# Moving the per-row normalisation of the rows sent to the experts from GpSimd to ScalarE, with a new shift vector and re-timed semaphore counts

A Trainium2 kernel in raw Bass, reviewed for correctness before it was run.

## The reference

~~~python
import numpy as np
import jax
import jax.numpy as jnp
def _softmax(x, axis=-1):
    return jax.nn.softmax(x, axis=axis)
def _gelu(x):
    return jax.nn.gelu(x, approximate=True)
def _silu(x):
    return jax.nn.silu(x)
def _sigmoid(x):
    return jax.nn.sigmoid(x)
def _layernorm(x, axis=-1, eps=1e-05):
    m = jnp.mean(x, axis=axis, keepdims=True)
    v = jnp.var(x, axis=axis, keepdims=True)
    return (x - m) / jnp.sqrt(v + eps)
def _scatter_add(tgt, idx, src, axis=0):
    return tgt.at[idx].add(src)
def _segment_sum(src, seg, n):
    return jax.ops.segment_sum(src, seg, n)
kernel_name = 'mk_seq_postln_d1_jaxref_r8_889007'
def setup_inputs(seed: int=0):
    np.random.seed(seed)
    _w = jnp.asarray
    def _L0_attn_setup():
        import jax, jax.numpy as jnp
        import numpy as np
        D_MODEL = 128
        N_HEADS = 16
        LAMBDA = 0.5
        EPS = 1e-09
        key = jax.random.key(seed)
        ks = jax.random.split(key, 5)
        B, L, D = (2, 256, D_MODEL)
        scale = 1.0 / np.sqrt(D)
        return {'x': jax.random.normal(ks[0], (B, L, D), dtype=jnp.float32), 'Wq': jax.random.normal(ks[1], (D, D), dtype=jnp.float32) * scale, 'bq': jnp.zeros((D,), dtype=jnp.float32), 'Wk': jax.random.normal(ks[2], (D, D), dtype=jnp.float32) * scale, 'bk': jnp.zeros((D,), dtype=jnp.float32), 'Wv': jax.random.normal(ks[3], (D, D), dtype=jnp.float32) * scale, 'bv': jnp.zeros((D,), dtype=jnp.float32), 'Wo': jax.random.normal(ks[4], (D, D), dtype=jnp.float32) * scale, 'bo': jnp.zeros((D,), dtype=jnp.float32)}
    _L0_attn_in = _L0_attn_setup()
    def _L0_ffn_setup():
        import jax, jax.numpy as jnp
        import numpy as np
        JITTER_EPS = 0.01
        def phi_routing(logits, jitter_eps=JITTER_EPS):
            m, sel = jax.lax.top_k(logits, 2)
            T, E = logits.shape
            m1 = m[:, :1]
            factor1 = jnp.maximum(jnp.abs(logits), m1)
            mask1 = (m1 - logits) / factor1 > 2.0 * jitter_eps
            p1 = jax.nn.softmax(jnp.where(mask1, -jnp.inf, logits), axis=-1)
            mult1 = jnp.take_along_axis(p1, sel[:, :1], axis=-1)
            m2 = m[:, 1:2]
            factor2 = jnp.maximum(jnp.abs(logits), m2)
            mask2 = (m2 - logits) / factor2 > 2.0 * jitter_eps
            drop_top1 = jnp.arange(E)[None, :] == sel[:, :1]
            p2 = jax.nn.softmax(jnp.where(mask2 | drop_top1, -jnp.inf, logits), axis=-1)
            mult2 = jnp.take_along_axis(p2, sel[:, 1:2], axis=-1)
            return (jnp.concatenate([mult1, mult2], axis=-1), sel)
        key = jax.random.key(seed)
        k = jax.random.split(key, 5)
        B, S, H, F, E = (1, 64, 128, 512, 8)
        return {'hidden_states': jax.random.normal(k[0], (B, S, H), jnp.float32), 'gate_w': jax.random.normal(k[1], (E, H), jnp.float32) * 0.02, 'w1': jax.random.normal(k[2], (E, F, H), jnp.float32) * 0.02, 'w2': jax.random.normal(k[3], (E, H, F), jnp.float32) * 0.02, 'w3': jax.random.normal(k[4], (E, F, H), jnp.float32) * 0.02}
    _L0_ffn_in = _L0_ffn_setup()
    _d = {'L0_attn_x': _L0_attn_in['x'], 'L0_attn_Wq': _L0_attn_in['Wq'], 'L0_attn_bq': _L0_attn_in['bq'], 'L0_attn_Wk': _L0_attn_in['Wk'], 'L0_attn_bk': _L0_attn_in['bk'], 'L0_attn_Wv': _L0_attn_in['Wv'], 'L0_attn_bv': _L0_attn_in['bv'], 'L0_attn_Wo': _L0_attn_in['Wo'], 'L0_attn_bo': _L0_attn_in['bo'], 'L0_ffn_gate_w': _L0_ffn_in['gate_w'], 'L0_ffn_w1': _L0_ffn_in['w1'], 'L0_ffn_w2': _L0_ffn_in['w2'], 'L0_ffn_w3': _L0_ffn_in['w3']}
    _x0 = _d['L0_attn_x']
    _d['L0_attn_x'] = jax.random.normal(jax.random.fold_in(jax.random.key(seed), 1), (16, 512, 128), dtype=_x0.dtype)
    del _x0
    return _d
def reference(L0_attn_x, L0_attn_Wq, L0_attn_bq, L0_attn_Wk, L0_attn_bk, L0_attn_Wv, L0_attn_bv, L0_attn_Wo, L0_attn_bo, L0_ffn_gate_w, L0_ffn_w1, L0_ffn_w2, L0_ffn_w3):
    def _L0_attn_ref(x, Wq, bq, Wk, bk, Wv, bv, Wo, bo):
        import jax, jax.numpy as jnp
        import numpy as np
        D_MODEL = 128
        N_HEADS = 16
        LAMBDA = 0.5
        EPS = 1e-09
        B, L, D = x.shape
        H = N_HEADS
        dk = D // H
        def heads(y):
            return y.reshape(B, L, H, dk).transpose(0, 2, 1, 3)
        Q = heads(x @ Wq.T + bq)
        K = heads(x @ Wk.T + bk)
        V = heads(x @ Wv.T + bv)
        scores = jnp.einsum('bhqd,bhkd->bhqk', Q, K) / jnp.sqrt(jnp.float32(dk))
        probs = jax.nn.softmax(scores, axis=-1)
        intervened = probs.at[:, :, :, 0].set(0.0)
        denom = jnp.clip(intervened.sum(axis=-1, keepdims=True), 1e-09, None)
        intervened = intervened / denom
        combined = probs + LAMBDA * (intervened - probs)
        attn_out = jnp.einsum('bhqk,bhkd->bhqd', combined, V)
        attn_out = attn_out.transpose(0, 2, 1, 3).reshape(B, L, D)
        return attn_out @ Wo.T + bo
    def _L0_ffn_ref(hidden_states, gate_w, w1, w2, w3):
        import jax, jax.numpy as jnp
        import numpy as np
        JITTER_EPS = 0.01
        def phi_routing(logits, jitter_eps=JITTER_EPS):
            m, sel = jax.lax.top_k(logits, 2)
            T, E = logits.shape
            m1 = m[:, :1]
            factor1 = jnp.maximum(jnp.abs(logits), m1)
            mask1 = (m1 - logits) / factor1 > 2.0 * jitter_eps
            p1 = jax.nn.softmax(jnp.where(mask1, -jnp.inf, logits), axis=-1)
            mult1 = jnp.take_along_axis(p1, sel[:, :1], axis=-1)
            m2 = m[:, 1:2]
            factor2 = jnp.maximum(jnp.abs(logits), m2)
            mask2 = (m2 - logits) / factor2 > 2.0 * jitter_eps
            drop_top1 = jnp.arange(E)[None, :] == sel[:, :1]
            p2 = jax.nn.softmax(jnp.where(mask2 | drop_top1, -jnp.inf, logits), axis=-1)
            mult2 = jnp.take_along_axis(p2, sel[:, 1:2], axis=-1)
            return (jnp.concatenate([mult1, mult2], axis=-1), sel)
        B, S, H = hidden_states.shape
        E = w1.shape[0]
        x = hidden_states.reshape(-1, H)
        logits = x @ gate_w.T
        routing_weights, selected = phi_routing(logits)
        T = x.shape[0]
        wte = jnp.zeros((T, E), x.dtype).at[jnp.arange(T)[:, None], selected].add(routing_weights)
        out = jnp.zeros_like(x)
        for e in range(E):
            h = jax.nn.silu(x @ w1[e].T) * (x @ w3[e].T)
            out = out + wte[:, e:e + 1] * (h @ w2[e].T)
        return out.reshape(B, S, H)
    x = L0_attn_x
    x = _layernorm(x + _L0_attn_ref(x, L0_attn_Wq, L0_attn_bq, L0_attn_Wk, L0_attn_bk, L0_attn_Wv, L0_attn_bv, L0_attn_Wo, L0_attn_bo), axis=-1)
    x = _layernorm(x + _L0_ffn_ref(x, L0_ffn_gate_w, L0_ffn_w1, L0_ffn_w2, L0_ffn_w3), axis=-1)
    return x
_drawn_inputs = setup_inputs
def setup_inputs(seed=0):
    import zlib
    import numpy as np
    out = dict(_drawn_inputs(seed))
    spreads = {'L0_attn_bq': (0.0, 0.756),
     'L0_attn_bk': (0.0, 0.8),
     'L0_attn_bv': (0.0, 0.1),
     'L0_attn_bo': (0.0, 0.1)}
    factors = {'L0_ffn_gate_w': 3.968, 'L0_ffn_w1': 3.481, 'L0_ffn_w2': 3.463, 'L0_ffn_w3': 3.464}
    for name, (base, spread) in spreads.items():
        noise = np.random.default_rng([zlib.crc32(name.encode()), seed]).standard_normal(out[name].shape)
        drawn = base * np.exp(spread * noise) if base else spread * noise
        out[name] = jnp.asarray(drawn.astype(out[name].dtype))
    for name, factor in factors.items():
        out[name] = (out[name] * factor).astype(out[name].dtype)
    return out
~~~

## The kernel before

This version passed the check below.

Parts that the change does not touch are left out, as marked.

~~~python
from contextlib import ExitStack
import numpy as np
import concourse.bass as bass
from concourse import mybir
P = 128
NB, L, D = 16, 512, 128
NH = 16
DK = D // NH
NT = NB * L
QC = L // P
HG = 4
NG = NH // HG
VW = 32
PARTS = 3
KR = PARTS * PARTS * DK
KPLANES = 2 * PARTS
MB = 3
MR = 2
E, F = 8, 512
FC = F // P
HALVES = 2
TK = HALVES * P
REGION = NT + TK
FULL = 2 * NT // TK - (E - 1)
TILES = FULL + (2 * NT - FULL * TK) // P + E - 1
ROUTED = NB - 3
FIRST = 2 * ROUTED * L // TK - (E - 1)
ROW = 132
SKIP = 1 << 20
IDLE = 24
EPS = 1e-5
JITTER2 = 0.02
SCALE = float(1.0 / np.sqrt(np.float32(DK)))
BIG = 3.0e38
def layer(nc, xT, x, wqT, wkT, wvT, woT, bq, bk, bv, bo, gateT, w1T, w3T, w2T, out):
    f32, bf16, i32 = mybir.dt.float32, mybir.dt.bfloat16, mybir.dt.int32
    ALU, ACT, AXX = mybir.AluOpType, mybir.ActivationFunctionType, mybir.AxisListType.X
    q_parts_d = nc.dram_tensor("q_parts_d", [2, PARTS, DK, NH * L], bf16).ap()
    k_parts_d = nc.dram_tensor("k_parts_d", [2, KPLANES, DK, NH * L], bf16).ap()
    y_d = nc.dram_tensor("y_d", [2 * NT, D], f32).ap()
    rows_d = nc.dram_tensor("rows_d", [E * REGION + E * TK, ROW], f32).ap()
# ... lines 42 to 45 left out
    with ctx:
        def sb(name, shape, dt=f32):
            return ctx.enter_context(nc.sbuf_tensor(name + "_sb", shape, dt))
        def sem(name):
            return ctx.enter_context(nc.semaphore(name))
        regions = [sb(f"region{n}", [P, E * F]) for n in range(4)]
        QS = [regions[n][:, :].bitcast(bf16).rearrange("p (h q) -> p h q", h=NH) for n in (0, 1)]
        KS = [regions[n][:, :].bitcast(bf16).rearrange("p (h q) -> p h q", h=NH) for n in (2, 3)]
        W1, W3, W2 = regions[0], regions[2], regions[1]
        pt_flat = [sb(f"probs{n}", [P, HG * QC * L]) for n in range(2)]
        PT = [t[:, :].rearrange("p (j c q) -> p j c q", j=HG, c=QC) for t in pt_flat]
# ... lines 57 to 71 left out
        QM, KM = ([t[:, n, :] for n in range(MB)] for t in maxima_sb)
        full = [sb(f"full_{n}", [P, L]) for n in "qk"]
        qk_parts = [sb(f"{n}_parts", [P, PARTS, L], bf16) for n in "qk"]
        VE = [sb(f"values{n}", [P, QC, NH, VW]) for n in range(2)]
        notkey0 = sb("notkey0", [P, 1])
        warm = sb("warm", [P, 1])
        rowmax = [sb(f"rowmax{n}", [P, HG * QC]) for n in range(2)]
        negmax = [sb(f"negmax{n}", [HG * QC, P]) for n in range(2)]
        negmax_parts = [sb(f"negmax_parts{n}", [HG * QC, MR, P], bf16) for n in range(2)]
        TN = sb("TN", [P, NG, L // VW, VW])
        recips = sb("recips", [P, 3, NG * QC * HG])
        T1, T2 = (sb(n, [P, NG, L // VW, DK]) for n in ("T1", "T2"))
        attn = sb("attn", [P, L // VW, NG, DK])
        attnT = sb("attnT", [D, L])
        attn_out = sb("attn_out", [P, QC, D + E])
        ysum = sb("ysum", [P, QC, D])
        stats = sb("stats", [P, QC, 6])
        meanvar = sb("meanvar", [P, QC, 2])
        minushalf, rstd = (sb(n, [P, QC]) for n in ("minushalf", "rstd"))
        LL = sb("logits", [P, 2, QC, E])
        rev = sb("rev", [P, QC, E])
        eoff = sb("eoff", [P, E])
        top = sb("top", [P, 2, QC])
        mags = sb("magnitudes", [P, QC, E])
        rank = sb("rank", [P, QC])
        H = sb("H", [P, 2, QC, E])
        Hs = sb("Hs", [P, QC, E])
        place = sb("place", [P, QC, E])
        dist = sb("dist", [P, 2, QC, E])
        absl = sb("absl", [P, QC, E])
        factor = sb("factor", [P, 2, QC, E])
        kept = sb("kept", [P, 2, QC, E])
        expd = sb("expd", [P, 2, QC, E])
        wsum = sb("wsum", [P, 2, QC])
# ... lines 106 to 109 left out
        XE = [sb(f"sent{n}", [P, QC, 2, ROW]) for n in range(2)]
        padrow = sb("padrow", [P, ROW])
        f_meanvar = sb("final_meanvar", [P, 2, QC, 2])
        f_vareps, f_negmean, f_rstd, f_shift = (sb(f"final_{n}", [P, 2, QC])
                                                for n in ("vareps", "negmean", "rstd", "shift"))
        f_stats = sb("final_stats", [P, 2, QC, 6])
        partition = sb("partition", [P, 1])
# ... lines 117 to 119 left out
        def table(words):
            first = table_at[0]
            table_at[0] += words
            return table_words[:, first:table_at[0]]
        expert, row0, woff, tile_step = (table(TILES) for n in range(4))
        cnt, tiles, cum, taken, move, upto, start = (table(E) for n in range(7))
# ... lines 126 to 128 left out
        def psum(name, banks):
            return ctx.enter_context(nc.psum_tensor(name, [P, banks, L], f32))
# ... lines 131 to 135 left out
        RING, YRING = 6, 3
        values_flat = VE[0][:, :, :, :].rearrange("p c h v -> p (c h v)")
        XG = [values_flat[:, n * HALVES * ROW:(n + 1) * HALVES * ROW].rearrange("p (w r) -> p w r", w=HALVES)
              for n in range(RING)]
        parts_flat = [t[:, :, :].rearrange("p t q -> p (t q)").bitcast(f32) for t in qk_parts]
        XGT = [parts_flat[1][:, n * TK:(n + 1) * TK] for n in range(2)]
        XB = [QM[0].bitcast(f32), QM[1].bitcast(f32),
              values_flat[:, RING * HALVES * ROW:RING * HALVES * ROW + TK], parts_flat[1][:, 2 * TK:3 * TK]]
        BRING = len(XB)
        at = 0
        SG = [carve(0, at + n * FC * TK, FC * TK).rearrange("p (c q) -> p c q", c=FC) for n in range(2)]
        at += 2 * FC * TK
        HH = [carve(0, at + n * FC * TK, FC * TK).rearrange("p (c q) -> p c q", c=FC) for n in range(2)]
        at += 2 * FC * TK
        YO = [carve(0, at + n * TK, TK).rearrange("p (w d) -> p w d", w=HALVES) for n in range(YRING)]
        W1T, W3T = ([t[:, :] for t in ts] for ts in (xT_sb, full))
        up_ps, lin_ps = (mx_ps[:, 2 * n:2 * n + 2, :].rearrange("p k (c q) -> p (k c) q", q=TK) for n in range(2))
        xgt_ps, y_ps = ring_ps[0][:, 0, :], ring_ps[1][:, 0, :]
        def tile_by_expert(first, last):
            words = (last - first) * E
            return [parts_flat[0][0:1, n * words:(n + 1) * words].rearrange("p (t e) -> p t e", e=E) for n in range(2)]
        FRING, RRING = 6, 4
# ... lines 158 to 160 left out
        RES = [carve3(2 * FRING + n) for n in range(RRING)]
# ... lines 162 to 201 left out
        UNITS, STEPS = NB * NG, 2 * QC
        PERIODS = range(-3 * NG, NB * NG)
        def is_unit(u):
            return 0 <= u < UNITS
        def is_seq(b):
            return 0 <= b < NB
        BEHIND = {(0, 3): ("k1", 2), (1, 3): ("v0", 1), (1, 5): ("v1", 1), (1, 7): ("px", -2),
                  (2, 5): ("wo0", -1), (2, 7): ("wo1", -1), (3, 3): ("q0", 3), (3, 5): ("q1", 3), (3, 7): ("k0", 3)}
        ONCE = {(-2 * NG, 4): ("gc", 0), (-2 * NG + 1, 0): ("gw", 0)}
        ROUTE = {(0, 0): range(0, 3), (0, 2): range(3, 6), (0, 4): range(6, 9), (1, 0): range(9, 10), (1, 4): range(10, 13),
# ... lines 212 to 230 left out
        TAIL_RING = {(1, 1): ("px", NB - 2), (5, 0): ("wo0", NB - 1), (5, 1): ("wo1", NB - 1),
                     (15, 1): ("px", NB - 1)}
        TAIL = ring_count
# ... lines 234 to 278 left out
        SPARE, SENT = 16, 16 * 2 * QC
        NORM, LN, RT, SENT_STEPS, OFFS = 8, 2 * QC, 20, QC + 3, QC + 1
        block = ctx.enter_context(nc.Block())
        @block.sync
        def _(sp):
# ... lines 284 to 382 left out
            load_x(NB - 1)
            sp.wait_ge(s_scattered, SPARE + SENT * ROUTED)
            sp.wait_ge(s_tab_done, 1)
            sp.wait_ge(s_pv_ready, UNITS - NG)
# ... lines 387 to 405 left out
            for t in range(TILES):
# ... lines 407 to 410 left out
                elif t == FIRST:
                    sp.wait_ge(s_scattered, SPARE + SENT * NB)
                    sp.wait_ge(s_pad, 16 * E)
                    sp.wait_ge(s_tab_done, 3)
# ... lines 415 to 440 left out
        def _(pe):
            def ring_bank(*what):
                n = ring_at[what]
                if n >= 3:
                    pe.wait_ge(s_ring_done, n - 2 if n < TAIL else n)
                return bank_of(n)
            def maxima(u, c):
# ... lines 448 to 619 left out
        def _(act):
            for dst, src in ((bq_sb, bq), (bk_sb, bk)):
                nc.scalar.dma_start(dst[:, :], src).then_inc(s_biases_qk, 16)
            act.wait_ge(s_pool_const, 1)
            nc.scalar.activation(warm[:, :], ones[:, 0:1], ACT.Identity).then_inc(s_warm, 1)
            act.wait_ge(s_biases_qk, 16 * 2)
            def ring_bank(*what):
                act.wait_ge(s_ring_ready, ring_at[what] + 1)
                return bank_of(ring_at[what])
            def exp_chunk(u, i):
                if i == 0 and u >= 2:
                    act.wait_ge(s_pv_ready, u - 1)
                nc.scalar.activation(PT[u % 2][:, i // QC, i % QC, :], ring_bank("st", u, i),
                                     ACT.Exp, scale=SCALE).then_inc(s_ring_done, 1)
            def negmax_rows(u):
                if u >= 2:
                    act.wait_ge(s_m_split, u - 1)
                nc.scalar.activation(negmax[u % 2][:, :], ring_bank("mT", u)[0:HG * QC, 0:P], ACT.Copy)\
                  .then_inc(s_ring_done, 1)
            def behind(name, b):
                if name == "gc":
                    act.wait_ge(s_weights, s_weights_last)
                    nc.scalar.activation(wog_sb[:, 0:D], wo_sb[:, :], ACT.Copy, scale=0.5).then_inc(s_woh, 1)
                bank = ring_bank(name, b)
                if name in ("q0", "q1", "k0", "k1"):
                    which = int(name[0] == "k")
                    if b > 0:
                        act.wait_ge(*split_done(b - 1, which))
                    done = nc.scalar.activation(full[which][:, half(name)], bank[:, 0:L // 2], ACT.Identity,
                                                bias=(bq_sb, bk_sb)[which][:, 0:1])
                elif name == "gc":
                    nc.scalar.activation(wvg_sb[:, D:D + E], bank[:, 0:E], ACT.Copy)
                    done = nc.scalar.activation(ysum[:, 0:2, :], bank[:, P:3 * P].rearrange("p (n d) -> p n d", n=2), ACT.Copy)
                elif name == "gw":
                    nc.scalar.activation(wog_sb[:, D:D + E], bank[:, 0:E], ACT.Copy)
                    done = nc.scalar.activation(bog_sb[:, :], bank[:, E:2 * E], ACT.Copy)
                elif name in ("v0", "v1"):
                    chunks = slice(QC // 2 * int(name[1:]), QC // 2 * (int(name[1:]) + 1))
                    if b == 0:
                        act.wait_ge(s_const_dve, 10)
                    if b >= 2:
                        act.wait_ge(s_pv_ready, NG * (b - 1))
                    if b >= 3:
                        act.wait_ge(s_pre, 2 * (b - 2))
                    rows = bank[:, 0:QC // 2 * (D + E)].rearrange("p (c d) -> p c d", c=QC // 2)
                    nc.scalar.activation(xgate[b % 3][:, chunks, :], rows[:, :, D:D + E], ACT.Copy)
                    done = nc.scalar.activation(VE[b % 2][:, chunks, :, DK:2 * DK],
                                                rows[:, :, 0:D].rearrange("p c (h d) -> p c h d", h=NH), ACT.Copy)
                elif name in ("wo0", "wo1"):
                    chunks = slice(QC // 2 * int(name[2:]), QC // 2 * (int(name[2:]) + 1))
                    if b > 0:
                        act.wait_ge(s_ysum, b)
                        act.wait_ge(s_pre, 2 * b)
                    done = nc.scalar.activation(attn_out[:, chunks, :], bank[:, 0:QC // 2 * (D + E)]
                                                .rearrange("p (c d) -> p c d", c=QC // 2), ACT.Copy)
# ... lines 675 to 678 left out
            def load_first_queries(u):
                act.wait_ge(*stored(0, 0))
                act.wait_ge(s_ones, 1)
                if u < MB:
                    for j in range(HG):
                        nc.scalar.dma_start(maxima_rows(QM, u, j), maxima_queries(u, j)).then_inc(maxima_in(u)[0], 16)
                nc.scalar.dma_start(score_rows(QS[0], u), score_queries(0, u)).then_inc(qk_loaded(u)[0], 16)
            def magnitudes(b):
                act.wait_ge(s_logits, b + 1)
                if b > 0:
                    act.wait_ge(s_rt, RT * b)
                nc.scalar.activation(mags[:, :, :], LL[:, 0, :, :], ACT.Abs).then_inc(s_mags, 1)
            def routing_exp(b):
                act.wait_ge(s_rt, RT * b + 8)
                nc.scalar.activation(expd[:, :, :, :], dist[:, :, :, :], ACT.Exp, scale=-1.0).then_inc(s_expd, 1)
            for p in PERIODS:
                b, g = divmod(p, NG)
                for k in range(STEPS):
                    if is_unit(p):
                        exp_chunk(p, 2 * k)
                        exp_chunk(p, 2 * k + 1)
                    if k == 1 and is_unit(p + 1):
                        negmax_rows(p + 1)
                    if (p, k) in ONCE:
                        behind(*ONCE[p, k])
                        if ONCE[p, k] == ("gw", 0):
                            for u in (0, 1):
                                load_first_queries(u)
                    if (g, k) in BEHIND:
                        name, off = BEHIND[g, k]
                        if is_seq(b + off):
                            behind(name, b + off)
                            if (name, b + off) == ("v1", 0):
                                for u in (2, 3):
                                    load_first_queries(u)
                    if (g, k) == (0, 2) and is_seq(b - 2):
                        magnitudes(b - 2)
                    if (g, k) == (0, 6) and is_seq(b - 2):
                        routing_exp(b - 2)
            def copy_weights(t):
                if t >= 2:
                    act.wait_ge(s_lin, t - 1)
                if t == FIRST:
                    act.wait_ge(s_tab_done, 3)
                expert = act.value_load(woff_i[0:1, t:t + 1], min_val=0, max_val=(E - 1) * F)
                for to, held in ((W1T, W1), (W3T, W3)):
                    nc.scalar.activation(to[t % 2], held[:, bass.ds(expert, F)], ACT.Copy, scale=2.0)\
                      .then_inc(s_w_copied, 1)
            def small_tile_in(t):
                act.wait_ge(s_xgt_ready, t - FULL + 1)
                n = P * halves(t)
                nc.scalar.activation(XGT[t % 2][:, 0:n], xgt_ps[:, TK * (t % 2):TK * (t % 2) + n], ACT.Copy)\
                  .then_inc(s_xgt, 1)
            act.wait_ge(s_tab_done, 1)
            act.wait_ge(s_w13, 16 * 2 * NG)
            act.wait_ge(*split_done(NB - 1, 1))
            copy_weights(0)
            for t in range(TILES):
                if is_tile(t + 1):
                    copy_weights(t + 1)
                act.wait_ge(s_up, t + 1)
                if t == 0:
                    act.wait_ge(s_pv_ready, UNITS - 1)
                n = P * halves(t)
                nc.scalar.activation(SG[t % 2][:, :, 0:n], up_ps[:, :, 0:n], ACT.Silu).then_inc(s_silu, 1)
                if FULL <= t + 1 < TILES:
                    small_tile_in(t + 1)
                if t in (0, 10):
                    magnitudes(NB - 2 if t == 0 else NB - 1)
                if t in (1, 13):
                    routing_exp(NB - 2 if t == 1 else NB - 1)
                for place in range(2):
                    if (t, place) in TAIL_RING:
                        behind(*TAIL_RING[t, place])
            for b in range(NB):
                act.wait_ge(s_f_rstd, 3 * (b + 1))
                if b >= RRING:
                    act.wait_ge(s_f_stored[b % RRING], 16 * (b // RRING))
                for c in range(QC):
                    last = nc.scalar.activation(RES[b % RRING][:, c, :], sum_ps[b % 4][:, P * c:P * (c + 1)], ACT.Identity,
                                                scale=f_rstd[:, b % 2, c:c + 1], bias=f_shift[:, b % 2, c:c + 1])
                last.then_inc(s_f_norm, 1)
        @block.vector
        def _(dve):
            V = nc.vector
# ... lines 764 to 770 left out
            def clear(n):
# ... lines 772 to 774 left out
                cst(V.tensor_scalar(VE[n][:, 0, :, 2 * DK + 1], VE[n][:, 0, :, 2 * DK + 1], notkey0[:, 0:1],
                                    None, ALU.mult))
                cst(V.memset(XE[n][:, :, :, :], 0.0))
            dve.wait_ge(s_const, 1)
            clear(0)
# ... lines 780 to 782 left out
            dve.wait_ge(s_k0_step, 1)
            V.tensor_tensor(exact[:, :], exact[:, :], parts[:, 0, :], ALU.subtract).then_inc(s_k0_step, 1)
            dve.wait_ge(s_k0_step, 2)
            V.tensor_copy(parts[:, 1, :], exact[:, :]).then_inc(s_k0_step, 1)
            dve.wait_ge(s_k0_step, 3)
            V.tensor_tensor(parts[:, 2, :], exact[:, :], parts[:, 1, :], ALU.subtract).then_inc(s_k0_split, 1)
            V.memset(regions[3][64:P, :], two_ones).then_inc(s_ones, 1)
            clear(1)
            def maxima(u, c):
                n = QC * u + c
                if c == 0 and u >= 2:
                    dve.wait_ge(s_ring_ready, ring_at["mT", u - 2] + 1)
                dve.wait_ge(s_mx_ready, n + 1)
                V.tensor_reduce(rowmax[u % 2][:, :].rearrange("p (j c) -> p j c", c=QC)[:, :, c], mx_ps[:, :, :], axis=AXX,
                                op=ALU.max, negate=True).then_inc(s_mx_done, 1)
            def sums_by_query(u):
                b, g = divmod(u, NG)
                if g == 0 and b > 0:
                    dve.wait_ge(s_norm, NORM * (b - 1) + 7)
                dve.wait_ge(s_pv_ready, u + 1)
                V.transpose(TN[:, g, :, :].rearrange("p c v -> p (c v)"), acc_ps[:, 0, :]).then_inc(s_acc_drained, 1)
            SUMS = TN[:, :, :, :].rearrange("p g c v -> p (g c) v")
            def second_sums(b):
                dve.wait_ge(s_acc_drained, NG * (b + 1))
                dve.wait_ge(s_norm, NORM * b)
                V.scalar_tensor_tensor(out=recips[:, 1, :], in0=SUMS[:, :, 2 * DK], scalar=1e-9, in1=SUMS[:, :, 2 * DK + 1],
                                       op0=ALU.mult, op1=ALU.max).then_inc(s_norm, 1)
            def reciprocals(b):
                dve.wait_ge(s_norm, NORM * b + 2)
                V.reciprocal(recips[:, 0, :], recips[:, 0, :]).then_inc(s_norm, 1)
            def attn_to_rows(b):
                dve.wait_ge(s_norm, NORM * (b + 1))
                if b > 0:
                    dve.wait_ge(s_ring_ready, ring_at["wo1", b - 1] + 1)
                V.transpose(attnT[:, :], attn[:, :, :, :].rearrange("p c g d -> p (c g d)")).then_inc(s_at, 1)
            def ln_stats(b, chunks):
                dve.wait_ge(s_ysum, b + 1)
                for c in chunks:
                    V.bn_stats(stats[:, c, :], ysum[:, c, :]).then_inc(s_ln, 1)
            def ln_moments(b, chunks):
                if b > 0:
                    dve.wait_ge(s_sent_step, SENT_STEPS * (b - 1) + QC)
                for c in chunks:
                    dve.wait_ge(s_ln, LN * b + c + QC)
                    V.bn_aggr(meanvar[:, c, :], stats[:, c, :]).then_inc(s_ln, 1)
            H1, H2 = H[:, 0, :, :], H[:, 1, :, :]
            L1, L2 = LL[:, 0, :, :], LL[:, 1, :, :]
            def per_chunk(x):
                return x.unsqueeze(2).to_broadcast([P, QC, E])
            def per_choice(x):
                return x.unsqueeze(1).to_broadcast([P, 2, QC, E])
            def route(rb, step):
                par = rb % 2
                def rt(n):
                    dve.wait_ge(s_rt, RT * rb + n)
                if step in (0, 6):
                    if step == 0:
# ... lines 840 to 843 left out
                elif step in (1, 7):
                    rt(step)
                    s = step // 6
                    done = V.scalar_tensor_tensor(out=dist[:, s, :, :], in0=LL[:, s, :, :], scalar=-1.0,
                                                  in1=per_chunk(top[:, s, :]), op0=ALU.mult, op1=ALU.add)
                elif step in (2, 8):
                    rt(step)
                    done = V.scalar_tensor_tensor(out=absl[:, :, :], in0=dist[:, step // 6, :, :], scalar=0.0,
                                                  in1=rev[:, :, :], op0=ALU.is_equal, op1=ALU.mult)
                elif step in (3, 9):
                    rt(step)
                    done = V.tensor_reduce(rank[:, :], absl[:, :, :], axis=AXX, op=ALU.max)
                elif step in (4, 10):
                    rt(step)
                    done = V.tensor_tensor(H1 if step == 4 else H2, absl[:, :, :], per_chunk(rank[:, :]), ALU.is_equal)
                elif step == 5:
                    rt(step)
                    done = V.scalar_tensor_tensor(out=L2, in0=H1, scalar=-BIG, in1=L1, op0=ALU.mult, op1=ALU.add)
                elif step == 11:
                    rt(step)
# ... lines 864 to 868 left out
                elif step == 13:
                    rt(step)
                    done = V.scalar_tensor_tensor(out=kept[:, :, :, :], in0=factor[:, :, :, :], scalar=JITTER2,
                                                  in1=dist[:, :, :, :], op0=ALU.mult, op1=ALU.is_ge)
                elif step == 14:
                    rt(step)
                    dve.wait_ge(s_expd, rb + 1)
                    done = V.tensor_tensor(factor[:, :, :, :], kept[:, :, :, :], expd[:, :, :, :], ALU.mult)
                elif step == 15:
                    rt(step)
                    done = V.tensor_reduce(wsum[:, :, :], factor[:, :, :, :], axis=AXX, op=ALU.add)
                elif step == 16:
                    rt(step)
                    if is_seq(rb - 2):
                        dve.wait_ge(s_scattered, SPARE + SENT * (rb - 1))
                    done = V.reciprocal(XE[par][:, :, :, D + 1].rearrange("p c s -> p s c"), wsum[:, :, :])
                elif step == 17:
                    dve.wait_ge(s_offs, OFFS * (rb + 1))
                    done = V.tensor_tensor(place[:, :, :], prefix[:, 0, :, :], offs[:, 0:QC, :], ALU.add)
                elif step == 18:
                    rt(step)
                    done = V.tensor_tensor(factor[:, :, :, :], H[:, :, :, :], per_choice(place[:, :, :]), ALU.mult)
                elif step == 19:
                    rt(step)
# ... lines 893 to 899 left out
            def whole_tiles(n, rows):
                tb(V.tensor_copy(tabi[:, :], n))
                tb(V.tensor_scalar(tabi[:, :], tabi[:, :], rows.bit_length() - 1, None, ALU.logical_shift_right))
                tb(V.tensor_copy(tiles, tabi[:, :]))
            def running_sum():
# ... lines 905 to 909 left out
                tb(V.tensor_tensor(cum, of[:, E:2 * E], of[:, E - 4:2 * E - 4], ALU.add))
            def tile_places(first, last):
                ge, gn = tile_by_expert(first, last)
                which = slice(first, last)
# ... lines 914 to 923 left out
                tb(V.tensor_reduce(no, gn, axis=AXX, op=ALU.add))
            def tile_rows(first, last, rows):
                which = slice(first, last)
                no = tile_step[:, 0:last - first]
# ... lines 928 to 1081 left out
        def _(pool):
            G = nc.gpsimd
# ... lines 1084 to 1100 left out
            cst(G.iota(partition[:, :], pattern=[[0, 1]], base=0, channel_multiplier=1,
                       allow_small_or_imprecise_dtypes=True))
            cst(G.tensor_scalar(notkey0[:, :], partition[:, :], 0.0, None, ALU.is_gt))
            cst(G.iota(dest[:, :, :], pattern=[[NT, 2], [P, QC]], base=0, channel_multiplier=1,
                       allow_small_or_imprecise_dtypes=True))
# ... lines 1106 to 1110 left out
            def split_negmax(u):
# ... lines 1112 to 1116 left out
                G.tensor_tensor(negmax_parts[u % 2][:, 1, :], negmax[u % 2][:, :], negmax_parts[u % 2][:, 0, :],
                                ALU.subtract).then_inc(s_m_split, 1)
            def split_qk(b, which):
                n = split_no(b, which)
# ... lines 1121 to 1125 left out
                pool.wait_ge(s_split_step, 3 * n + 1)
                G.tensor_tensor(exact[:, :], exact[:, :], parts[:, 0, :], ALU.subtract).then_inc(s_split_step, 1)
                pool.wait_ge(s_split_step, 3 * n + 2)
                G.tensor_copy(parts[:, 1, :], exact[:, :]).then_inc(s_split_step, 1)
                pool.wait_ge(s_split_step, 3 * n + 3)
                G.tensor_tensor(parts[:, 2, :], exact[:, :], parts[:, 1, :], ALU.subtract).then_inc(s_split, 1)
            def values_without_key0(b):
                VEb = VE[b % 2]
# ... lines 1134 to 1139 left out
                pool.wait_ge(s_v_step, 3 * b + 1)
                G.tensor_scalar(VEb[:, 0, :, DK:2 * DK], VEb[:, 0, :, 0:DK], notkey0[:, 0:1], None,
                                ALU.mult).then_inc(s_v_step, 1)
                G.tensor_copy(VEb[:, 1:QC, :, DK:2 * DK], VEb[:, 1:QC, :, 0:DK]).then_inc(s_v_step, 1)
            SUMS = TN[:, :, :, :].rearrange("p g c v -> p (g c) v")
            z = SUMS[:, :, 2 * DK]
            product, second, inverse2 = (recips[:, n, :] for n in range(3))
            def product_of_sums(b):
                pool.wait_ge(s_norm, NORM * b + 1)
                G.tensor_tensor(product, second, z, ALU.mult).then_inc(s_norm, 1)
            def normalise(b):
                def by_head(t):
# ... lines 1152 to 1154 left out
                pool.wait_ge(s_norm, NORM * b + 3)
                G.tensor_tensor(inverse2, product, z, ALU.mult).then_inc(s_norm, 1)
                pool.wait_ge(s_norm, NORM * b + 4)
                G.tensor_tensor(product, product, second, ALU.mult).then_inc(s_norm, 1)
                G.tensor_tensor(by_head(T2), SUMS[:, :, DK:2 * DK], per_head(2), ALU.mult).then_inc(s_norm, 1)
                pool.wait_ge(s_norm, NORM * b + 6)
                G.tensor_tensor(by_head(T1), SUMS[:, :, 0:DK], per_head(0), ALU.mult).then_inc(s_norm, 1)
                pool.wait_ge(s_norm, NORM * b + 7)
                if b > 0:
# ... lines 1164 to 1169 left out
                    pool.wait_ge(s_weights, s_weights_last)
                G.tensor_tensor(x_sb[:, :, :], x_sb[:, :, :],
                                bo_sb[:, :].unsqueeze(1).to_broadcast([P, QC, D]), ALU.add).then_inc(s_xb, 1)
            def residual(b):
                pool.wait_ge(s_ring_done, ring_at["wo1", b] + 1)
                if b > 0:
                    pool.wait_ge(s_logits, b)
                G.tensor_tensor(pregate[:, :, :], attn_out[:, :, D:D + E], xgate[b % 3][:, :, :], ALU.add)\
                 .then_inc(s_pre, 1)
                pool.wait_ge(s_xb, b + 1)
                if b > 0:
                    pool.wait_ge(s_sent_step, SENT_STEPS * b)
                G.tensor_tensor(ysum[:, :, :], attn_out[:, :, 0:D], x_sb[:, :, :], ALU.add).then_inc(s_ysum, 1)
            def inverse_deviation(b):
                pool.wait_ge(s_ln, LN * (b + 1))
                G.tensor_scalar(rstd[:, :], meanvar[:, :, 1], EPS, 4.0, ALU.add, ALU.mult).then_inc(s_rstd, 1)
                pool.wait_ge(s_rstd, 2 * b + 1)
                pool.wait_ge(s_pre, 2 * b + 1)
                G.tensor_tensor(pregate[:, :, :], pregate[:, :, :],
                                bog_sb[:, :].unsqueeze(1).to_broadcast([P, QC, E]), ALU.add).then_inc(s_pre, 1)
                G.tensor_tensor(rstd[:, :], rstd[:, :], minushalf[:, :], ALU.pow).then_inc(s_rstd, 1)
                pool.wait_ge(s_rstd, 2 * b + 2)
                pool.wait_ge(s_pre, 2 * b + 2)
                if b > 0:
                    pool.wait_ge(s_rt, RT * b)
                    pool.wait_ge(s_mags, b)
                G.tensor_tensor(LL[:, 0, :, :], pregate[:, :, :],
                                rstd[:, :].unsqueeze(2).to_broadcast([P, QC, E]), ALU.mult).then_inc(s_logits, 1)
            def send_x(b):
                pool.wait_ge(s_rstd, 2 * (b + 1))
                if b >= 2:
                    pool.wait_ge(s_scattered, SPARE + SENT * (b - 1))
                first, second = XE[b % 2][:, :, 0, 0:D], XE[b % 2][:, :, 1, 0:D]
                for c in range(QC):
                    G.tensor_scalar(first[:, c, :], ysum[:, c, :], meanvar[:, c, 0:1], rstd[:, c:c + 1],
                                    ALU.subtract, ALU.mult).then_inc(s_sent_step, 1)
                pool.wait_ge(s_sent_step, SENT_STEPS * b + QC)
                G.tensor_copy(second, first).then_inc(s_sent_step, 1)
                G.tensor_copy(XE[b % 2][:, :, :, D].bitcast(i32).rearrange("p c s -> p s c"), dest[:, :, :])\
                 .then_inc(s_sent_step, 1)
                pool.wait_ge(s_sent_step, SENT_STEPS * b + QC + 2)
                G.tensor_scalar(dest[:, :, :], dest[:, :, :], float(L), None, ALU.add).then_inc(s_sent_step, 1)
            def count_rows(b):
                pool.wait_ge(s_ring_done, ring_at["px", b] + 1)
                if b > 0:
                    pool.wait_ge(s_rt, RT * (b - 1) + 18)
                if b == ROUTED + 1:
                    pool.wait_ge(s_tab_done, 1)
                if b > 0:
                    pool.wait_ge(s_offs, OFFS * b)
                G.tensor_copy(offs[:, 0, :], offs[:, QC, :] if b > 0 else eoff[:, :]).then_inc(s_offs, 1)
                for c in range(QC):
                    pool.wait_ge(s_offs, OFFS * b + 1 + c)
                    G.tensor_tensor(offs[:, c + 1, :], offs[:, c, :], prefix[:, 1, c, :], ALU.add).then_inc(s_offs, 1)
            def scatter(b, s, chunks=range(QC)):
                pool.wait_ge(s_rt, RT * (b + 1))
                pool.wait_ge(s_sent_step, SENT_STEPS * (b + 1))
                for c in chunks:
                    G.indirect_dma_start(rows_d, bass.IndirectOffsetOnAxis(ap=pos[b % 2][:, s, c:c + 1], axis=0),
                                         XE[b % 2][:, c, s, :], None).then_inc(s_scattered, 16)
            r = E * REGION
            G.dma_start(rows_d[r:r + E * TK, :].rearrange("(e p) w -> p e w", p=P),
                        padrow[:, :].unsqueeze(1).to_broadcast([P, E * HALVES, ROW])).then_inc(s_scattered, 16)
            for p in PERIODS:
                b, g = divmod(p, NG)
                if is_unit(p + 1):
                    split_negmax(p + 1)
                if g == 1 and is_seq(b - 1):
                    product_of_sums(b - 1)
                if g == 3 and is_seq(b - 1):
                    inverse_deviation(b - 1)
                if g == 0:
                    if is_seq(b - 3):
                        scatter(b - 3, 0)
                    if is_seq(b - 2):
                        pool.wait_ge(s_rt, RT * (b - 2) + 9)
                    if is_seq(b - 1):
                        add_bo(b - 1)
                if g == 1:
                    if is_seq(b - 1):
                        normalise(b - 1)
                    if is_seq(b + 2):
                        split_qk(b + 2, 0)
                if g == 2:
                    if is_seq(b - 2):
                        count_rows(b - 2)
                    if is_seq(b + 2) and b + 2 > 0:
                        split_qk(b + 2, 1)
                    if is_seq(b - 3):
                        scatter(b - 3, 1)
                    if is_seq(b - 1):
                        residual(b - 1)
                    if is_seq(b + 1):
                        values_without_key0(b + 1)
                if g == 3:
                    if is_seq(b - 1):
                        send_x(b - 1)
                    if b == NB - 1:
                        for s in range(2):
                            scatter(b - 2, s)
            def chunk(n):
                return n // QC, range(n % QC, n % QC + 1)
            def tail(t):
                b = NB - 1
                if t == 0:
                    add_bo(b)
                elif t == 1:
                    product_of_sums(b)
                    normalise(b)
                elif t == 2:
                    count_rows(b - 1)
                elif t == 5:
                    residual(b)
                elif t == 7:
                    inverse_deviation(b)
                elif t == 17:
                    send_x(b)
                elif t == 18:
                    count_rows(b)
                elif 20 <= t < 20 + 2 * QC:
                    scatter(b, *chunk(t - 20))
                if 6 <= t < 6 + 2 * QC:
                    scatter(b - 1, *chunk(t - 6))
            for t in range(TILES):
                tail(t)
                pool.wait_ge(s_y, t + 1)
                for w in range(halves(t)):
                    G.indirect_dma_start(y_d, bass.IndirectOffsetOnAxis(
                        ap=XG[t % RING][:, w, D:D + 1].bitcast(i32), axis=0), YO[t % YRING][:, w, :], None,
                        bounds_check=2 * NT - 1, oob_is_err=False).then_inc(s_y_out[t % YRING], 16)
            for b in range(NB):
                n = b % 2
                pool.wait_ge(s_f_step, 2 * QC * (b + 1))
                if b >= 2:
                    pool.wait_ge(s_f_norm, b - 1)
                G.tensor_scalar(f_negmean[:, n, :], f_meanvar[:, n, :, 0], -1.0, None, ALU.mult).then_inc(s_f_rstd, 1)
                pool.wait_ge(s_f_vareps, b + 1)
                G.tensor_tensor(f_rstd[:, n, :], f_vareps[:, n, :], minushalf[:, :], ALU.pow).then_inc(s_f_rstd, 1)
                pool.wait_ge(s_f_rstd, 3 * b + 2)
                G.tensor_tensor(f_shift[:, n, :], f_negmean[:, n, :], f_rstd[:, n, :], ALU.mult).then_inc(s_f_rstd, 1)
_SHAPES = {
    "xT": (D, NT), "x": (NT, D), "wqT": (D, D), "wkT": (D, D), "wvT": (D, D), "woT": (D, D),
# ... lines 1312 to 1314 left out
def kernel(**inputs):
# ... lines 1316 to 1334 left out
    args = [nc.dram_tensor(k, list(_SHAPES[k]), mybir.dt.float32, kind="ExternalInput").ap() for k in _SHAPES]
    out = nc.dram_tensor("out", [NT, D], mybir.dt.float32, kind="ExternalOutput").ap()
# ... lines 1337 to 1340 left out
~~~

## The change

The change takes the four per-chunk `(ysum - mean) * rstd` operations out of the GpSimd function `send_x` and runs them on ScalarE as `Identity` activations with a per-partition scale and bias. GpSimd now computes `shift = -mean * rstd` at the end of `inverse_deviation`. ScalarE writes the first copy of each row into `XE` between its exponentials. GpSimd's `finish_sent` then makes the second copy, writes the destination column and advances `dest`, so GpSimd has less work per sequence.

~~~diff
--- before.py
+++ after.py
@@ -86,9 +86,9 @@
         attn_out = sb("attn_out", [P, QC, D + E])
         ysum = sb("ysum", [P, QC, D])
         stats = sb("stats", [P, QC, 6])
         meanvar = sb("meanvar", [P, QC, 2])
-        minushalf, rstd = (sb(n, [P, QC]) for n in ("minushalf", "rstd"))
+        minushalf, rstd, shift = (sb(n, [P, QC]) for n in ("minushalf", "rstd", "shift"))
         LL = sb("logits", [P, 2, QC, E])
         rev = sb("rev", [P, QC, E])
         eoff = sb("eoff", [P, E])
         top = sb("top", [P, 2, QC])
@@ -690,8 +690,15 @@
                 nc.scalar.activation(mags[:, :, :], LL[:, 0, :, :], ACT.Abs).then_inc(s_mags, 1)
             def routing_exp(b):
                 act.wait_ge(s_rt, RT * b + 8)
                 nc.scalar.activation(expd[:, :, :, :], dist[:, :, :, :], ACT.Exp, scale=-1.0).then_inc(s_expd, 1)
+            def normed_rows(b, c):
+                if c == 0:
+                    act.wait_ge(s_rstd, 4 * (b + 1))
+                    if b >= 2:
+                        act.wait_ge(s_scattered, SPARE + SENT * (b - 1))
+                nc.scalar.activation(XE[b % 2][:, c, 0, 0:D], ysum[:, c, :], ACT.Identity, scale=rstd[:, c:c + 1],
+                                     bias=shift[:, c:c + 1]).then_inc(s_sent_step, 1)
             for p in PERIODS:
                 b, g = divmod(p, NG)
                 for k in range(STEPS):
                     if is_unit(p):
@@ -710,8 +717,10 @@
                             behind(name, b + off)
                             if (name, b + off) == ("v1", 0):
                                 for u in (2, 3):
                                     load_first_queries(u)
+                    if g == 0 and k % 2 == 1 and is_seq(b - 2):
+                        normed_rows(b - 2, k // 2)
                     if (g, k) == (0, 2) and is_seq(b - 2):
                         magnitudes(b - 2)
                     if (g, k) == (0, 6) and is_seq(b - 2):
                         routing_exp(b - 2)
@@ -744,8 +753,11 @@
                 if FULL <= t + 1 < TILES:
                     small_tile_in(t + 1)
                 if t in (0, 10):
                     magnitudes(NB - 2 if t == 0 else NB - 1)
+                if t in (2, 16):
+                    for c in range(QC):
+                        normed_rows(NB - 2 if t == 2 else NB - 1, c)
                 if t in (1, 13):
                     routing_exp(NB - 2 if t == 1 else NB - 1)
                 for place in range(2):
                     if (t, place) in TAIL_RING:
@@ -820,9 +832,9 @@
                 for c in chunks:
                     V.bn_stats(stats[:, c, :], ysum[:, c, :]).then_inc(s_ln, 1)
             def ln_moments(b, chunks):
                 if b > 0:
-                    dve.wait_ge(s_sent_step, SENT_STEPS * (b - 1) + QC)
+                    dve.wait_ge(s_rstd, 4 * b)
                 for c in chunks:
                     dve.wait_ge(s_ln, LN * b + c + QC)
                     V.bn_aggr(meanvar[:, c, :], stats[:, c, :]).then_inc(s_ln, 1)
             H1, H2 = H[:, 0, :, :], H[:, 1, :, :]
@@ -1181,29 +1193,28 @@
                     pool.wait_ge(s_sent_step, SENT_STEPS * b)
                 G.tensor_tensor(ysum[:, :, :], attn_out[:, :, 0:D], x_sb[:, :, :], ALU.add).then_inc(s_ysum, 1)
             def inverse_deviation(b):
                 pool.wait_ge(s_ln, LN * (b + 1))
+                if b > 0:
+                    pool.wait_ge(s_sent_step, SENT_STEPS * (b - 1) + QC)
                 G.tensor_scalar(rstd[:, :], meanvar[:, :, 1], EPS, 4.0, ALU.add, ALU.mult).then_inc(s_rstd, 1)
-                pool.wait_ge(s_rstd, 2 * b + 1)
+                pool.wait_ge(s_rstd, 4 * b + 1)
                 pool.wait_ge(s_pre, 2 * b + 1)
                 G.tensor_tensor(pregate[:, :, :], pregate[:, :, :],
                                 bog_sb[:, :].unsqueeze(1).to_broadcast([P, QC, E]), ALU.add).then_inc(s_pre, 1)
                 G.tensor_tensor(rstd[:, :], rstd[:, :], minushalf[:, :], ALU.pow).then_inc(s_rstd, 1)
-                pool.wait_ge(s_rstd, 2 * b + 2)
+                pool.wait_ge(s_rstd, 4 * b + 2)
                 pool.wait_ge(s_pre, 2 * b + 2)
                 if b > 0:
                     pool.wait_ge(s_rt, RT * b)
                     pool.wait_ge(s_mags, b)
                 G.tensor_tensor(LL[:, 0, :, :], pregate[:, :, :],
                                 rstd[:, :].unsqueeze(2).to_broadcast([P, QC, E]), ALU.mult).then_inc(s_logits, 1)
-            def send_x(b):
-                pool.wait_ge(s_rstd, 2 * (b + 1))
-                if b >= 2:
-                    pool.wait_ge(s_scattered, SPARE + SENT * (b - 1))
+                G.tensor_tensor(shift[:, :], meanvar[:, :, 0], rstd[:, :], ALU.mult).then_inc(s_rstd, 1)
+                pool.wait_ge(s_rstd, 4 * b + 3)
+                G.tensor_scalar(shift[:, :], shift[:, :], -1.0, None, ALU.mult).then_inc(s_rstd, 1)
+            def finish_sent(b):
                 first, second = XE[b % 2][:, :, 0, 0:D], XE[b % 2][:, :, 1, 0:D]
-                for c in range(QC):
-                    G.tensor_scalar(first[:, c, :], ysum[:, c, :], meanvar[:, c, 0:1], rstd[:, c:c + 1],
-                                    ALU.subtract, ALU.mult).then_inc(s_sent_step, 1)
                 pool.wait_ge(s_sent_step, SENT_STEPS * b + QC)
                 G.tensor_copy(second, first).then_inc(s_sent_step, 1)
                 G.tensor_copy(XE[b % 2][:, :, :, D].bitcast(i32).rearrange("p c s -> p s c"), dest[:, :, :])\
                  .then_inc(s_sent_step, 1)
@@ -1244,8 +1255,10 @@
                     if is_seq(b - 2):
                         pool.wait_ge(s_rt, RT * (b - 2) + 9)
                     if is_seq(b - 1):
                         add_bo(b - 1)
+                    if is_seq(b - 2):
+                        finish_sent(b - 2)
                 if g == 1:
                     if is_seq(b - 1):
                         normalise(b - 1)
                     if is_seq(b + 2):
@@ -1261,10 +1274,8 @@
                         residual(b - 1)
                     if is_seq(b + 1):
                         values_without_key0(b + 1)
                 if g == 3:
-                    if is_seq(b - 1):
-                        send_x(b - 1)
                     if b == NB - 1:
                         for s in range(2):
                             scatter(b - 2, s)
             def chunk(n):
@@ -1277,14 +1288,16 @@
                     product_of_sums(b)
                     normalise(b)
                 elif t == 2:
                     count_rows(b - 1)
+                elif t == 4:
+                    finish_sent(b - 1)
                 elif t == 5:
                     residual(b)
                 elif t == 7:
                     inverse_deviation(b)
                 elif t == 17:
-                    send_x(b)
+                    finish_sent(b)
                 elif t == 18:
                     count_rows(b)
                 elif 20 <= t < 20 + 2 * QC:
                     scatter(b, *chunk(t - 20))
~~~

## The check

The check is the build for the chip, then a run in the instruction-level simulator with its race detector on. The run must end, and the outputs must be finite and agree with the reference within bounds. The ways it can end:

A. it passes
B. a data race: two accesses to the same memory (SBUF, PSUM or DRAM) that nothing orders, a PSUM bank conflict among them
C. a semaphore race: a wait that different increments can meet, or an increment or clear that is not ordered with a wait and can change what the wait sees
D. deadlock or hang: instructions wait on each other for ever, whether the build finds the cycle, the simulator stops, or the run times out
E. NaN or inf turns up in an output or on the way
F. wrong values: finite, but they differ from the reference by more than the check allows
G. a read of memory that was never written or still holds another tile's data, or an access out of bounds
H. the build refuses the kernel: no space, an operand or instruction that the hardware rules do not allow, or a check of the builder such as low-precision accumulation
I. the chip stops the program with an error

## The review, before the run

Notation: s is a sequence, and (b,g) is a period. SENT_STEPS is 7, OFFS is 5 and SENT is 128.

**`s_sent_step`, now raised by two engines.** ScalarE gives steps 1–4 and GpSimd gives 5–7.
- `finish_sent(s)` waits for 7s+4, so GpSimd's increments follow ScalarE's.
- ScalarE's next four need `s_rstd` at 4(s+2). That comes after `residual(s+1)`, which waits for `SENT_STEPS * b` = 7(s+1).
- The two engines' increments therefore cannot interleave.

**`s_rstd`.** There are four increments per sequence, and the waits are 4b+1, 4b+2, 4b+3, 4(b+1), and 4b in `ln_moments`. All visible users were updated.

**Buffers.**
- `rstd` and `shift` are rewritten only after `pool.wait_ge(s_sent_step, SENT_STEPS * (b - 1) + QC)`, so ScalarE has finished reading them.
- `meanvar` is rewritten after `s_rstd >= 4 * b`, which covers both the variance read and the new mean read.
- `ysum` is rewritten after step 7 of the previous sequence, which includes ScalarE's reads.
- The in-place negation of `shift` waits for 4b+3.
- GpSimd's writes to the second copy and to column D no longer wait on `s_scattered` directly. They inherit it through 7s+4 from `normed_rows`.
- The initial clear of `XE` reaches ScalarE through a VectorE, GpSimd and `s_rstd` chain.

**Trips.** `normed_rows` and `finish_sent` each run for s = 0..13 in the main loop, at period (s+2,0). Sequence 14 runs at t=2 and t=4, and 15 at t=16 and t=17. Each sequence is handled once and in order, so `dest` still advances once per sequence.

**Deadlock.**
- ScalarE at (s+2,0), k=1 needs `inverse_deviation(s)`, which GpSimd issues in (s+1,3).
- GpSimd's `finish_sent` needs ScalarE through k=7 of its own period. Those ScalarE steps need nothing that GpSimd does later; `split_negmax(p+1)` comes first.
- In the tail, GpSimd reaches t=4 after `s_y >= 4` and t=17 after `s_y >= 17`, by which time ScalarE is at or past the needed tile.

**Least trusted: `s_scattered`.**
- Before, `send_x(s)` in (s+1,3) made GpSimd wait for 16+128(s-1) before it issued `scatter(s-1, 0)` in (s+2,0). That wait has moved to ScalarE.
- GpSimd's remaining chain proves only that scatters through s-3 have landed.
- `scatter(s-2, 1)`, issued in (s+1,2), and `scatter(s-1, 0)` can now be in flight together by semaphore order alone. ScalarE's wait, and VectorE's in routing step 16, could in principle be met by the later group's counts.
- SP's wait for `SPARE + SENT * ROUTED` has the same gap, because `scatter(13)` in (15,3) no longer follows `send_x(14)`.
- The Trainium skill's DMA page warns of two in-flight DMAs sharing one semaphore. On hardware this is weaker than it was.
- Against a failure here: the two groups are nearly two periods apart (about one period at the (15,3) end), and all come from the one GpSimd queue. In a run the older counts should land first.
- The earlier version had the same shape in its tail. `scatter(14)` at t=6..13 was issued with no visible wait for `scatter(13)`, and then both routing step 16 and `send_x(15)` waited for 16+128·14. That version passed. This tolerance is inferred, since parts of the code are not shown.

**Numerics.** `x*rstd - mean*rstd` in fp32 differs from the old form by rounding only. Routing uses `LL`, whose formula is unchanged, so expert choices do not move.

**Build.** Per-partition scale and bias on `Identity` are already used in the final normalisation. The new tensor holds 16 bytes per partition. `meanvar[:, :, 0]` is a legal strided read.

Chances: A 57%, B 8%, C 23%, D 4%, E 1%, F 2%, G 1%, H 3%, I 1%.

Forecast: A

## The result

The version failed with a semaphore race.

~~~text
SemaphoreRace: Pool (I-22448) increments semaphore 153:scattered from 144 to 160 and is not ordered after Activation (I-15108)'s wait for it >= 144, which can be met by Pool (I-22069) (incremented it to 16), Pool (I-22324) (incremented it to 32), Pool (I-22327) (incremented it to 48), Pool (I-22330) (incremented it to 64), Pool (I-22333) (incremented it to 80), Pool (I-22398) (incremented it to 96), Pool (I-22401) (incremented it to 112), Pool (I-22404) (incremented it to 128), Pool (I-22407) (incremented it to 144) and also by Pool (I-22324) (incremented it to 32), Pool (I-22327) (incremented it to 48), Pool (I-22330) (incremented it to 64), Pool (I-22333) (incremented it to 80), Pool (I-22398) (incremented it to 96), Pool (I-22401) (incremented it to 112), Pool (I-22404) (incremented it to 128), Pool (I-22407) (incremented it to 144) and this update: on hardware the wait may pass after either.
~~~

## The repair

A later version passed the same check. Against the failing version:

~~~diff
--- before.py
+++ after.py
@@ -688,20 +688,18 @@
                 if b > 0:
                     act.wait_ge(s_rt, RT * b)
                 nc.scalar.activation(mags[:, :, :], LL[:, 0, :, :], ACT.Abs).then_inc(s_mags, 1)
             def routing_exp(b):
                 act.wait_ge(s_rt, RT * b + 8)
                 nc.scalar.activation(expd[:, :, :, :], dist[:, :, :, :], ACT.Exp, scale=-1.0).then_inc(s_expd, 1)
             def normed_rows(b, c):
                 if c == 0:
                     act.wait_ge(s_rstd, 4 * (b + 1))
-                    if b >= 2:
-                        act.wait_ge(s_scattered, SPARE + SENT * (b - 1))
                 nc.scalar.activation(XE[b % 2][:, c, 0, 0:D], ysum[:, c, :], ACT.Identity, scale=rstd[:, c:c + 1],
                                      bias=shift[:, c:c + 1]).then_inc(s_sent_step, 1)
             for p in PERIODS:
                 b, g = divmod(p, NG)
                 for k in range(STEPS):
                     if is_unit(p):
                         exp_chunk(p, 2 * k)
                         exp_chunk(p, 2 * k + 1)
                     if k == 1 and is_unit(p + 1):
@@ -1190,18 +1188,20 @@
                  .then_inc(s_pre, 1)
                 pool.wait_ge(s_xb, b + 1)
                 if b > 0:
                     pool.wait_ge(s_sent_step, SENT_STEPS * b)
                 G.tensor_tensor(ysum[:, :, :], attn_out[:, :, 0:D], x_sb[:, :, :], ALU.add).then_inc(s_ysum, 1)
             def inverse_deviation(b):
                 pool.wait_ge(s_ln, LN * (b + 1))
                 if b > 0:
                     pool.wait_ge(s_sent_step, SENT_STEPS * (b - 1) + QC)
+                if b >= 2:
+                    pool.wait_ge(s_scattered, SPARE + SENT * (b - 1))
                 G.tensor_scalar(rstd[:, :], meanvar[:, :, 1], EPS, 4.0, ALU.add, ALU.mult).then_inc(s_rstd, 1)
                 pool.wait_ge(s_rstd, 4 * b + 1)
                 pool.wait_ge(s_pre, 2 * b + 1)
                 G.tensor_tensor(pregate[:, :, :], pregate[:, :, :],
                                 bog_sb[:, :].unsqueeze(1).to_broadcast([P, QC, E]), ALU.add).then_inc(s_pre, 1)
                 G.tensor_tensor(rstd[:, :], rstd[:, :], minushalf[:, :], ALU.pow).then_inc(s_rstd, 1)
                 pool.wait_ge(s_rstd, 4 * b + 2)
                 pool.wait_ge(s_pre, 2 * b + 2)
                 if b > 0:
~~~

## Which parts matter

Each of these was run through the same check:

- only the part of the repair at lines 697 to 698 (from `if b >= 2:`) of the failing version: failed with a data race ("RaceCondition: Single-core race (core 0) / WRITE(sent0_sb) without proper synchronization with prior op READ(sent0_sb) that updates scattered to 32, but this WRITE only waited on scattered >= 0. The prior op is SDMA packets on SWDGE queue 0 (qPoolDynamic) engines 0,1,2,3,4,5,6,7,8,9,10,11,12,13,14,15 (#1 on engine 0). / Prior Instruction I-22310 :  PL DMACopy out=[dt.float32@rows_d_set:[[132, 69632], [1, 132]]] in=[dt.float32@sent0_sb_set:[[1056, 128], [1, 132]], dt.int32@pos0_sb_set:[[8, 128], [1, 1]], R[Pool_last_index_22308]] queue=qPoolDynamic mode=C")
- only the part of the repair at lines 1199 to 1199 (from `G.tensor_scalar(rstd[:, :], meanvar[:, :, 1], EPS, 4.0, ALU.add, ALU.m`) of the failing version: passed the check

## Why

**Which trip.** In `normed_rows`, ScalarE executes `act.wait_ge(s_scattered, SPARE + SENT * (b - 1))`. With `SPARE` = 16 and `SENT` = 128, the value 144 belongs to b = 2, the first trip that has this wait. It runs in period (4,0), at k = 1.

**Intended increments.** The padding DMA gives 16. The eight DMAs of `scatter(0, 0)` and `scatter(0, 1)` give 8 × 16 = 128. These are the nine increments of the first list in the message, I-22069 to I-22407. The wait is meant to say that scatter 0 has finished reading `XE[0]`.

**The tenth increment.** GpSimd issues `scatter(b - 3, 0)`, here `scatter(1, 0)`, in the same period (4,0). Its first DMA takes the count from 144 to 160, so it is I-22448.
- `scatter(1, 0)` stands ahead of `finish_sent(2)` in that period. `finish_sent(2)` is the first GpSimd call that waits for ScalarE's rows of sequence 2.
- `scatter(1, 0)` itself waits only for `s_rt` at 40 and `s_sent_step` at 14. Both concern sequence 1.
- GpSimd therefore raises the count without knowing that ScalarE's wait has passed.

No earlier GpSimd wait shows that the first nine DMAs have completed. The semaphore can thus reach 144 with one of the nine missing and the tenth present. The message's second list is such a set: the eight DMAs of scatter 0 plus I-22448, without I-22069, again 9 × 16 = 144.

**What the change removed.** In the passing version, `send_x(2)` in period (3,3) made GpSimd wait for the same 144 before it went on to (4,0). That wait guarded `XE` and also separated one scatter group's counts from the next. The change moved it to ScalarE. The first duty went with it and the second was lost.

**The repair.** The line that cures it is the new GpSimd wait in `inverse_deviation`, `pool.wait_ge(s_scattered, SPARE + SENT * (b - 1))`.
- For b = 2 it runs in (3,3), when exactly 144 has been issued. `scatter(1, 0)` can only follow it.
- The same order holds for b up to 14. In (15,3), `inverse_deviation(14)` stands before the two `scatter(b - 2, s)` calls.
- ScalarE's `s_rstd` wait for 4(b+1) comes after that GpSimd wait, so the protection of `XE` reaches ScalarE too.

That part alone passed. It is a real cure for this fault, because it restores the order.

Deleting ScalarE's own wait is neither needed nor sufficient. Alone, it gave a data race: a write to `sent0_sb` against the scatter DMA that takes the count to 32 and may still be reading that buffer. Beside the GpSimd wait, the deletion removes a redundant wait.

**Not settled.** In the tail, the repair's wait for b = 15 runs at t = 7, after `scatter(14)` chunk 0 has been issued at t = 6. What is printed does not explain why the checker accepts that, nor why it accepted `send_x(15)` at t = 17 in the old version.

## On a chip

The DMA page of the Trainium skill reports that on trn2, when in-flight DMAs share a semaphore, a wait can pass on a later DMA's early completions before the earlier one has landed. Here that could let ScalarE overwrite `XE` while a scatter still reads it, though the set named in the message lacks only the padding DMA, which reads `padrow`. From the code, the groups are about two periods apart (about one at the (15,3) end), so harm looks unlikely; no chip run is shown.

## The review in hindsight

The review named the cause but chose another letter. Under `s_scattered` it said "That wait has moved to ScalarE" and that the wait "could in principle be met by the later group's counts", which is the tool's message in substance.

It then dropped the finding at "In a run the older counts should land first." The check asks what is ordered, and nearly two periods of distance is not an order. Working b = 2 through would have shown the gap exactly. Nine increments make 144. GpSimd's (4,0) issues `scatter(1, 0)` before `finish_sent(2)`, and no GpSimd wait before it covers scatter 0.

The second excuse was "That version passed", drawn from the tail. For `send_x(15)` the case was not the same. In the old tail it waited on GpSimd itself, at t = 17, after all of `scatter(14)` had been issued at t = 6 to 13. Where VectorE's routing step 16, which the review also named, stands in that tail is not printed, so that comparison stays open. In the new main loop a different engine waits, and the next increment may come on either side of that wait. The review itself marked the tolerance as inferred, yet gave it enough weight to put A at 57% and C at 23%.

## What to carry to other kernels

When a wait moves to another engine, list everything the old engine did after it: the wait may also have kept that engine from issuing the next increments of the same semaphore. For a cumulative DMA count, check that the issuer knows each group has completed before it issues the next, or that the next group is ordered after every wait on the earlier value. Distance in time does not satisfy the race detector, and the DMA page of the Trainium skill reports early passes of this kind on trn2.
